# A change to a kernel

A Trainium2 kernel in raw Bass. Each change is traced through the code before it is run; then its result is given, and at the end why.

## The inputs

The reference program's inputs, by name, type and shape:

~~~text
x: float32 [50000, 128]
src: int32 [25000]
dst: int32 [25000]
edge_attr_32: float32 [25000, 32]
L0_gnn_W1: float32 [128, 256]
L0_gnn_b1: float32 [256]
L0_gnn_Wf1: float32 [256, 256]
L0_gnn_bf1: float32 [256]
L0_gnn_Wf2: float32 [256, 256]
L0_gnn_bf2: float32 [256]
L0_gnn_W2: float32 [256, 128]
L0_gnn_b2: float32 [128]
L1_gnn_Wq: float32 [128, 128]
L1_gnn_bq: float32 [128]
L1_gnn_Wk: float32 [128, 128]
L1_gnn_bk: float32 [128]
L1_gnn_Wv: float32 [128, 128]
L1_gnn_bv: float32 [128]
L1_gnn_We: float32 [32, 128]
L1_gnn_Wskip: float32 [128, 128]
L1_gnn_bskip: float32 [128]
L1_gnn_W1: float32 [128, 128]
L1_gnn_b1: float32 [128]
L1_gnn_W2: float32 [128, 128]
L1_gnn_b2: float32 [128]
~~~

## The kernel

This version passes the check below. Parts that the changes do not touch are left out, as marked.

~~~python
import concourse.bass as bass
from concourse import mybir
F32 = mybir.dt.float32
F32R = mybir.dt.float32r
BF16 = mybir.dt.bfloat16
I32 = mybir.dt.int32
ALU = mybir.AluOpType
ACT = mybir.ActivationFunctionType
AX = mybir.AxisListType
P = 128
NODES, EDGES = 50000, 25000
D, H2 = 128, 256
HEADS, HC, ED = 4, 32, 32
TE = -(-EDGES // P)
TL = -(-(-(-NODES // P) - TE) // 8) * 8
# ... lines 16 to 23 left out
def skewed(eng, count, steps, ring=4):
    most = max(lag for lag, _ in steps)
    head = -(-(most + ring) // ring) * ring
    turns = (count - head) // ring
    def turn(t, residue):
        for lag, body in steps:
            j = t - lag
            if not isinstance(j, int) or 0 <= j < count:
                body(j, (residue - lag) % ring)
    if turns < 1:
        for t in range(count + most):
            turn(t, t % ring)
        return
    for t in range(head):
        turn(t, t % ring)
    end = head + ring * turns
    with eng.Fori(head, end - ring + 1, ring) as i:
        for c in range(ring):
            turn(i + c, c)
    for t in range(end, count + most):
        turn(t, t % ring)
# ... lines 45 to 48 left out
class Counts:
    def __init__(self):
        self.total = {}
    def phase(self, count, rates, ring=4):
        return Phase(self, count, rates, ring)
class Phase:
    def __init__(self, counts, count, rates, ring):
        self.counts, self.count, self.ring = counts, count, ring
# ... lines 57 to 65 left out
    def at(self, name, j, n=None):
        rate = self.rate[name]
        return j * rate + (self.base.get(name, 0) + (rate if n is None else n))
    def ring_at(self, name, j, s, back=0):
        rate = self.rate[name + "*"]
        return (j - s) * (rate // self.ring) + (self.base.get(name + str(s), 0) + rate * (1 - back))
# ... lines 72 to 106 left out
    def at(self, name, b, q, n=None):
        r = self.rates[name]
        own = r[q] if n is None else n
        late = sum(x for x, e in zip(r, self.early) if not e)
        if isinstance(b, int) and b == 0:
            return self.base.get(name, 0) + sum(x for x, e in zip(r[:q], self.early) if e) + own
        if isinstance(b, int) and b == self.blocks:
            before = sum(x for x, e in zip(r[:q], self.early) if not e)
        else:
            before = sum(r[:q])
        return b * sum(r) + (self.base.get(name, 0) - late + before + own)
# ... lines 118 to 132 left out
def gnn_kernel(nc, a, out):
    tensors = {}
    def sb(name, shape, dt=F32):
        return nc.alloc_sbuf_tensor(name, list(shape), dt)
# ... lines 137 to 142 left out
    S = Sems()
    counts = Counts()
# ... lines 145 to 157 left out
    ident = sb("ident", [P, P])
# ... lines 159 to 180 left out
    psum = [nc.alloc_psum_tensor(f"bank{i}", [P, 512], F32) for i in range(8)]
# ... lines 182 to 191 left out
def prepare(nc, a, S, counts, m):
    ident, lead, carry, psum = m["ident"], m["lead"], m["carry"], m["psum"]
    from contextlib import ExitStack
    ctx = ExitStack()
    def sb(name, shape, dt=F32):
        return ctx.enter_context(nc.sbuf_tensor(name, list(shape), dt))
    with ctx:
# ... lines 199 to 209 left out
        part = sb("part", [P, 1])
# ... lines 211 to 235 left out
        ph = counts.phase(turns, {"sums_in*": 16, "row_floats": 1, "sums_built": 1, "stored*": 16,
                                  "hot": 4, "counted": 4}, ring=2)
        NV = [0]
        with nc.Block() as block:
            @block.sync
            def _(sp):
# ... lines 242 to 245 left out
                for lo in (0, FILL):
                    sp.dma_start(m["x_tab"][lo:lo + SLOTS, :].rearrange("(p n) c -> p n c", p=P),
                                 zeros[:].unsqueeze(1).to_broadcast([P, TE, XW])).then_inc(S["cleared"], 16)
# ... lines 249 to 255 left out
                def store(j, s):
                    sp.wait_ge(S["sums_built"], ph.at("sums_built", j))
                    sp.dma_start(m["sum_tab"][bass.ds(j * 4, 4), :, :].rearrange("t p f -> p t f"),
                                 sums[:, s, :, :]).then_inc(S["stored%d" % s], 16)
                skewed(sp, turns, [(0, rows), (1, store)], ring=2)
                for s in range(2):
                    sp.wait_ge(S["stored%d" % s], ph.ring_end("stored", s))
                sp.wait_ge(S["cleared"], 48)
            @block.gpsimd
            def _(pool):
# ... lines 266 to 268 left out
                nc.gpsimd.memset(ident[:], 0.0).then_inc(S["filled"], 1)
# ... lines 270 to 285 left out
            def _(dve):
# ... lines 287 to 308 left out
                def floats(j, s):
                    dve.wait_ge(S["sums_in%d" % s], ph.ring_at("sums_in", j, s))
                    if not isinstance(j, int) or j >= 2:
                        dve.wait_ge(S["stored%d" % s], ph.ring_at("stored", j, s, back=1))
# ... lines 313 to 343 left out
        with nc.Block() as block:
# ... lines 345 to 402 left out
            def _(pe):
# ... lines 404 to 411 left out
                for k in range(4):
                    w = TN // 4
                    nc.tensor.transpose(psum[7][0:w, k * P:(k + 1) * P], pos_f[:, k * w:(k + 1) * w],
                                        ident[:]).then_inc(S["pos_turned"], 1)
# ... lines 416 to 426 left out
        with nc.Block() as block:
            @block.sync
            def _(sp):
                def load(j, s):
                    if not isinstance(j, int) or j >= 4:
                        sp.wait_ge(S["scattered%d" % s], px.ring_at("scattered", j, s, back=1))
                    sp.dma_start(x_in[:, s, :, 0:D], a["x"].rearrange("(t p) c -> p t c", p=P)[:, bass.ds(j * 4, 4), :]
                                 ).then_inc(S["own_in%d" % s], 16)
                skewed(sp, turns, [(0, load)])
            @block.vector
            def _(dve):
                def fill(j, s):
                    if not isinstance(j, int) or j >= 4:
                        dve.wait_ge(S["scattered%d" % s], px.ring_at("scattered", j, s, back=1))
# ... lines 441 to 446 left out
            def _(pool):
                def scatter(j, s):
                    pool_wait(pool, S["x_row"], px.at("x_row", j), S["apart"])
                    pool_wait(pool, S["own_in%d" % s], px.ring_at("own_in", j, s), S["apart"])
# ... lines 451 to 460 left out
    def at(index, t):
        return bass.IndirectOffsetOnAxis(ap=index[:, t:t + 1], axis=0)
# ... lines 463 to 496 left out
def split_weights(nc, a, S, m):
    parts = [("w1", 1, H2, "L0_gnn_W1"), ("wf1", 2, H2, "L0_gnn_Wf1"), ("wf2", 2, H2, "L0_gnn_Wf2"),
             ("w2", 2, D, "L0_gnn_W2")]
    with nc.sbuf_tensor("b_rest", [P, H2], F32) as b_rest:
        with nc.Block() as block:
            @block.sync
            def _(sp):
# ... lines 504 to 506 left out
                for name, key, width in (("b1", "L0_gnn_b1", H2), ("bf1", "L0_gnn_bf1", H2),
                                         ("bf2", "L0_gnn_bf2", H2), ("b2", "L0_gnn_b2", D)):
                    sp.dma_start(m[name][:], a[key].partition_broadcast(P)).then_inc(S["biases_in"], 16)
                sp.wait_ge(S["biases_in"], 64)
            @block.scalar
            def _(act):
# ... lines 513 to 515 left out
                last.then_inc(S["w_hi"], 1)
                act.wait_ge(S["biases_in"], 64)
                nc.scalar.activation(m["bf2_parts"][:], m["bf2"][:], ACT.Copy).then_inc(S["b_hi"], 1)
            @block.vector
            def _(dve):
                dve.wait_ge(S["weights_in"], 64)
                dve.wait_ge(S["w_hi"], 1)
# ... lines 523 to 533 left out
                nc.vector.tensor_scalar(b_rest[:], b_rest[:], m["ident"][:, 1:2], None, ALU.mult
                                        ).then_inc(S["b_split"], 1)
# ... lines 536 to 538 left out
def product(nc, out, hi, lo, w_hi, w_lo, ks, bias=None):
    n, last = 0, None
# ... lines 541 to 545 left out
        last = nc.tensor.matmul(out, bias[0][:], bias[1][:], start=False, stop=True)
# ... lines 547 to 549 left out
        last = nc.tensor.matmul(out, x(k), w[:, k, :], start=(k == 0), stop=(k == ks - 1))
    return last
def local_pass(nc, a, S, counts, m):
    from contextlib import ExitStack
    ctx = ExitStack()
    def sb(name, shape, dt=F32):
        return ctx.enter_context(nc.sbuf_tensor(name, list(shape), dt))
# ... lines 557 to 564 left out
    psum, ident = m["psum"], m["ident"]
    v = nc.vector
    split_weights(nc, a, S, m)
    with ctx:
# ... lines 569 to 577 left out
        x_hi = sb("lx_hi", [P, 4, 2, H2], F32R)
        x_lo = sb("lx_lo", [P, 4, 2, H2], F32R)
# ... lines 580 to 608 left out
        ph = StaggerPhase(counts, blocks, early, rates)
# ... lines 610 to 634 left out
        def bank(b, q):
# ... lines 636 to 639 left out
        with nc.Block() as block:
# ... lines 641 to 678 left out
            def _(sp):
                def load(b, q, odd):
# ... lines 681 to 686 left out
                    sp.dma_start(x_in[:, h, :, :], m["x_tab"].rearrange("(t p) c -> p t c", p=P)[:, tiles(b, q), :]
                                 ).then_inc(S[f"own_in{h}"], 16)
# ... lines 689 to 714 left out
                for odd in range(2):
                    for g in range(G):
                        h = odd * G + g
                        sp.wait_ge(S[f"stored{h}"], counts.total[f"stored{h}"])
                        sp.wait_ge(S[f"stored_too{h}"], counts.total[f"stored_too{h}"])
            @block.tensor
            def _(pe):
                def turn(b, q, odd):
                    c, h = layer[q], odd * G + group[q]
                    if c == 0:
                        pe.wait_ge(S[f"own_in{h}"], landed(f"own_in{h}", block_of(b, q), odd, 1, 1))
# ... lines 726 to 728 left out
                    if prev:
                        pe.wait_ge(S["low"], ph.at("low", *prev))
# ... lines 731 to 735 left out
                    last.then_inc(S["turned"], 1)
                def multiply(b, q, odd):
                    c, n = layer[q], bank(b, q)
                    pe.wait_ge(S["high"], ph.at("high", b, q))
                    pe.wait_ge(S["low"], ph.at("low", b, q))
# ... lines 741 to 751 left out
                    last.then_inc(S["product"], 1)
                staggered(pe, blocks, Q, early, [(0, turn), (2, multiply)])
            @block.scalar
            def _(act):
                def high(b, q, odd):
                    n = H2 if layer[q] == 0 else 2 * H2
                    k = bank(b, q)
                    act.wait_ge(S["turned"], ph.at("turned", b, q))
                    prev = ph.back(b, q, 4)
                    if prev:
                        act.wait_ge(S["product"], ph.at("product", *prev))
                    nc.scalar.activation(x_hi[:, k].rearrange("p k n -> p (k n)")[:, 0:n], psum[k][:, 0:n],
                                         ACT.Copy).then_inc(S["high"], 1)
# ... lines 765 to 797 left out
            def _(dve):
# ... lines 799 to 807 left out
                def low(b, q, odd):
                    n = H2 if layer[q] == 0 else 2 * H2
                    k = bank(b, q)
                    dve.wait_ge(S["high"], ph.at("high", b, q))
                    v.tensor_tensor(x_lo[:, k].rearrange("p k n -> p (k n)")[:, 0:n], psum[k][:, 0:n],
                                    x_hi[:, k].rearrange("p k n -> p (k n)")[:, 0:n].bitcast(F32),
                                    ALU.subtract).then_inc(S["low"], 1)
# ... lines 815 to 834 left out
                def take(b, q, odd):
# ... lines 836 to 838 left out
                    stored = [0, 2, 4, 6, 8, 9] if store_class(c) == 0 else [1, 3, 5, 7]
                    at, blk = stored.index(c), block_of(b, q)
                    name = out_name(h, store_class(c))
                    if at > 0:
                        dve.wait_ge(S[name], landed(name, blk, odd, len(stored), at))
                    elif not isinstance(blk, int) or blk >= 2:
                        dve.wait_ge(S[name], landed(name, blk - 2, odd, len(stored), len(stored)))
                    if kind[c] == "end":
# ... lines 847 to 851 left out
                        dve.wait_ge(S["product"], ph.at("product", b, q))
                        v.scalar_tensor_tensor(out, y, b_scale, rest[:, h, :, :], ALU.mult, ALU.add
                                               ).then_inc(S["taken"], 1)
                    elif kind[c] == "last":
                        dve.wait_ge(S["rest_set"], ph.at("rest_set", b, q))
                        dve.wait_ge(S["product"], ph.at("product", b, q))
# ... lines 858 to 867 left out
                    else:
                        if c == 0:
                            v.tensor_copy(m["node_of"][:, tiles(b, q)], x_in[:, h, :, D])
                        dve.wait_ge(S["product"], ph.at("product", b, q))
# ... lines 872 to 877 left out
    def sb(name, shape, dt=F32):
        t = ctx.enter_context(nc.sbuf_tensor(name, list(shape), dt))
        m[name] = t
        return t
# ... lines 882 to 907 left out
def coupled_stage(nc, S, counts, m, kind, r, source, target, others):
    first, mid, end, final = (kind == k for k in ("first", "mid", "end", "last"))
    normed = first or mid
    rooted = normed or final
    pairs = TE // 2
# ... lines 913 to 916 left out
    v, psum, ident = nc.vector, m["psum"], m["ident"]
    own, rows, sums, y, u, rest = (m[n] for n in ("c_own", "c_rows", "c_sums", "y", "c_u", "c_rest"))
    xt, ss, inv = (m[n] for n in ("c_xt", "c_ss", "c_inv"))
# ... lines 920 to 922 left out
    ph = counts.phase(pairs, {
        "gathered*": 32, "own_in*": 16, "sums_in*": 16,
        "others_in*": 16 * len(others), "scaled": 2 if first else 0, "carried": 2, "summed": 2,
        "own_scaled": 1 if first else 0, "u_set": 1, "turned": 1, "copied": 1,
        "product": 1, "taken": 1, "rest_set": n_rest, "squared": 1 if normed else 0,
        "chain": 2 if final else 0, "clamped": 1 if rooted else 0,
# ... lines 929 to 931 left out
    def past(j, n):
        return not isinstance(j, int) or j >= n
# ... lines 934 to 937 left out
    with nc.Block() as block:
        @block.sync
        def _(sp):
            def load(j, s):
# ... lines 942 to 947 left out
                if first:
                    sp.dma_start(own[:, s, :, 0:XW], tiles(m["xo_tab"], j, XW)).then_inc(S[f"own_in{s}"], 16)
                else:
                    sp.dma_start(own[:, s, :, :], tiles(source, j, H2)).then_inc(S[f"own_in{s}"], 16)
# ... lines 952 to 963 left out
        def _(pool):
            def gather(j, s):
# ... lines 966 to 968 left out
                for i in range(2):
# ... lines 970 to 973 left out
                    ).then_inc(S[f"gathered{s}"], 16)
# ... lines 975 to 987 left out
        def _(pe):
            def add_up(i):
                def step(j, s):
                    pe.wait_ge(S["carried"], ph.at("carried", j, i + 1))
                    if i == 0:
                        pe.wait_ge(S[f"sums_in{s}"], ph.ring_at("sums_in", j, s))
# ... lines 994 to 998 left out
            def turn(j, s):
                pe.wait_ge(S["u_set"], ph.at("u_set", j))
                if past(j, 2):
                    pe.wait_ge(S["copied"], ph.at("copied", j - 2))
# ... lines 1003 to 1006 left out
                last.then_inc(S["turned"], 1)
            def multiply(j, s):
                pe.wait_ge(S["copied"], ph.at("copied", j))
# ... lines 1010 to 1014 left out
                last.then_inc(S["product"], 1)
            skewed(pe, pairs, [(0, add_up(0)), (2, turn), (0, add_up(1)), (3, multiply)])
        @block.scalar
        def _(act):
            n = ks * H2
            def copy(j, s):
                act.wait_ge(S["turned"], ph.at("turned", j))
                if past(j, 2):
                    act.wait_ge(S["product"], ph.at("product", j - 2))
                nc.scalar.activation(xt[:, s % 2].rearrange("p k n -> p (k n)")[:, 0:n], psum[2 + s % 2][:, 0:n],
                                     ACT.Copy).then_inc(S["copied"], 1)
# ... lines 1026 to 1039 left out
            def store(j, s):
                act.wait_ge(S[done], ph.at(done, j))
                act.dma_start(tiles(target, j, wout), y[:, s, :, 0:wout]).then_inc(S[f"stored{s}"], 16)
# ... lines 1043 to 1049 left out
            for s in range(4):
                act.wait_ge(S[f"stored{s}"], ph.ring_end("stored", s))
        @block.vector
        def _(dve):
# ... lines 1054 to 1057 left out
            def carry_on(i):
                p0 = (0, 96)[i]
                def step(j, s):
                    if i == 0:
                        dve.wait_ge(S[f"gathered{s}"], ph.ring_at("gathered", j, s))
# ... lines 1063 to 1077 left out
                    v.scalar_tensor_tensor(rows[p0:p0 + 32, s, i, 0:win], before,
                                           m["carry"][p0:p0 + 32, bass.ds(j * 2 + i, 1)],
# ... lines 1080 to 1082 left out
            def add_own(j, s):
                dve.wait_ge(S["summed"], ph.at("summed", j))
                dve.wait_ge(S[f"own_in{s}"], ph.ring_at("own_in", j, s))
                if past(j, 2):
                    dve.wait_ge(S["turned"], ph.at("turned", j - 2))
                if first:
                    v.tensor_copy(dinv[:, bass.ds(j * 2, 2)], own[:, s, :, D + 1])
                    v.tensor_copy(m["node_of"][:, bass.ds(j * 2, 2)], own[:, s, :, D])
                    root_deg, least = (m[n][:, bass.ds(j * 2, 2)] for n in ("c_root_deg", "c_least"))
# ... lines 1092 to 1100 left out
                for i in range(2):
                    last = v.scalar_tensor_tensor(
                        u[:, s % 2, i, 0:win], psum[s % 2][:, i * win:(i + 1) * win],
                        m["lead"][:, bass.ds(j * 2 + i, 1)],
                        u[:, s % 2, i, 0:win] if first else own[:, s, i, :], ALU.mult, ALU.add)
                last.then_inc(S["u_set"], 1)
            def add_rest(j, s):
                dve.wait_ge(S[f"others_in{s}"], ph.ring_at("others_in", j, s))
# ... lines 1109 to 1113 left out
                if final:
                    rest_step(v.tensor_tensor(pr[:, :, 0:D], zs[0][:, s, :, 0:D],
                                              m["b2"][:].unsqueeze(1).to_broadcast([P, 2, D]), ALU.add))
# ... lines 1117 to 1120 left out
                else:
                    rest_step(v.tensor_scalar(pr, zs[3][:, s, :, :], -1 / 3, None, ALU.mult))
                    for n, c in enumerate((1 / 3, 2 / 3, 0.5)):
                        dve.wait_ge(S["rest_set"], ph.at("rest_set", j, count[0]))
                        rest_step(v.scalar_tensor_tensor(pr, zs[n][:, s, :, :], c, pr, ALU.mult, ALU.add))
                if end:
                    dve.wait_ge(S["rest_set"], ph.at("rest_set", j, count[0]))
                    for i in range(2):
                        last = v.scalar_tensor_tensor(pr[:, i, :], m[f"bf2_{r}"][:], dinv[:, bass.ds(j * 2 + i, 1)],
                                                      pr[:, i, :], ALU.mult, ALU.add)
                    last.then_inc(S["rest_set"], 1)
            def take(j, s):
                bank, pr = psum[4 + s % 2], rest[:, s % 2, :, :]
                if past(j, 4):
                    dve.wait_ge(S[f"stored{s}"], ph.ring_at("stored", j, s, back=1))
                if normed:
                    dve.wait_ge(S["product"], ph.at("product", j))
                    for i in range(2):
                        last = v.scalar_tensor_tensor(y[:, s, i, :], bank[:, i * H2:(i + 1) * H2],
                                                      dinv[:, bass.ds(j * 2 + i, 1)], m[{"first": "b1", "mid": "bf1"}[kind]][:],
# ... lines 1141 to 1144 left out
                dve.wait_ge(S["product"], ph.at("product", j))
                by = scale_ if end else dinv
                for i in range(2):
                    last = v.scalar_tensor_tensor(y[:, s, i, 0:wout], bank[:, i * wout:(i + 1) * wout],
                                                  by[:, bass.ds(j * 2 + i, 1)], pr[:, i, 0:wout], ALU.mult, ALU.add)
# ... lines 1150 to 1157 left out
                        last = v.bn_aggr(m["c_mv"][:, s, i, :], m["stats"][:, s, i, :])
                    last.then_inc(S["chain"], 1)
            def clamp(j, s):
                if final:
                    dve.wait_ge(S["chain"], ph.at("chain", j))
                    v.tensor_scalar(ss[:, s, :], m["c_mv"][:, s, :, 1], LN_EPS, None, ALU.add
                                    ).then_inc(S["clamped"], 1)
                else:
                    dve.wait_ge(S["squared"], ph.at("squared", j))
                    if first:
                        dve.wait_ge(S["rows_known"], ph.at("rows_known", j))
                    v.tensor_tensor(ss[:, s, :], ss[:, s, :], m["c_least"][:, bass.ds(j * 2, 2)], ALU.max
                                    ).then_inc(S["clamped"], 1)
            def normalise(j, s):
                dve.wait_ge(S["inverted"], ph.at("inverted", j))
                for i in range(2):
                    last = v.tensor_scalar(y[:, s, i, 0:D], y[:, s, i, 0:D], m["c_mv"][:, s, i, 0:1],
                                           inv[:, s, i:i + 1], ALU.subtract, ALU.mult)
                last.then_inc(S["done"], 1)
            steps = [(0, carry_on(0)), (1, add_own), (0, carry_on(1)), (4, take)]
            if not normed:
                steps.insert(1, (4, add_rest))
            if rooted:
                steps.insert(len(steps) - 1, (5, clamp))
            if final:
                steps.append((ready, normalise))
            skewed(dve, pairs, steps)
def attention(nc, a, S, counts, m):
    from contextlib import ExitStack
    ctx = ExitStack()
    def sb(name, shape, dt=F32):
        t = ctx.enter_context(nc.sbuf_tensor(name, list(shape), dt))
        m[name] = t
        return t
# ... lines 1192 to 1198 stand in the diff
        sb("b_skip", [P, 1])
        sb("b_up", [P, 1])
        sb("b_down", [P, 1])
        sb("neg_half", [P, 2])
        scores(nc, a, S, counts, m)
        shares_beside_far(nc, a, S, counts, m)
        finish_coupled(nc, S, counts, m)
def scores(nc, a, S, counts, m):
    from contextlib import ExitStack
    ctx = ExitStack()
    def sb(name, shape, dt=F32):
# ... lines 1210 to 1223 stand in the diff
        al = sb("a_al", [P, 4, 2, HEADS])
        with nc.Block() as block:
            @block.sync
# ... lines 1227 to 1236 stand in the diff
                for name, key in (("b_skip", "bskip"), ("b_up", "b1"), ("b_down", "b2")):
# ... lines 1238 to 1246 stand in the diff
                                 values[:, s, :, :]).then_inc(S[f"stored{s}"], 16)
# ... lines 1248 to 1254 stand in the diff
                def gather(j, s):
                    if past(j, 4):
                        pool_wait(pool, S["turned"], ph.at("turned", j - 4), S["apart"])
                        pool_wait(pool, S[f"gathered{s}"], ph.ring_at("gathered", j, s, back=1), S["apart"])
                    for n, which in enumerate((m["src_row"], m["dst_row"])):
                        for i in range(2):
                            t = j * 2 + i
                            pool.indirect_dma_start(
                                out=rows[:, s, n * 2 + i, :], out_offset=None, in_=m["x1_tab"],
                                in_offset=bass.IndirectOffsetOnAxis(ap=which[:, t:t + 1], axis=0)
                            ).then_inc(S[f"gathered{s}"], 16)
                for j in range(pairs):
# ... lines 1267 to 1295 stand in the diff
            def _(act):
                def copy(j, s):
# ... lines 1298 to 1304 stand in the diff
                        act.wait_ge(S[f"stored{s}"], ph.ring_at("stored", j, s, back=1))
                    for i in range(2):
                        last = nc.scalar.activation(values[:, s, i, :], psum[2 + 2 * (s % 2) + i][:, D:2 * D], ACT.Copy)
                    last.then_inc(S["values"], 1)
                    if past(j, 2):
                        act.wait_ge(S["weighed"], ph.at("weighed", j - 2))
                    for i in range(2):
# ... lines 1312 to 1321 stand in the diff
                        last = v.tensor_tensor(weighed[:, s % 2, i, :], psum[2 + 2 * (s % 2) + i][:, 0:D],
                                               query[:, s % 2, i, :], ALU.mult)
                    last.then_inc(S["weighed"], 1)
                    dve.wait_ge(S["weighed"], ph.at("weighed", j))
                    v.tensor_reduce(al[:, s, :, :].rearrange("p i h -> p (i h)"),
                                    weighed[:, s % 2, :, :].rearrange("p i (h c) -> p (i h) c", c=HC),
                                    AX.X, ALU.add).then_inc(S["alpha"], 1)
# ... lines 1329 to 1335 stand in the diff
            if 0 <= t - start < count:
                body(t - start)
def shares_beside_far(nc, a, S, counts, m):
    from contextlib import ExitStack
    ctx = ExitStack()
    def sb(name, shape, dt=F32):
        return ctx.enter_context(nc.sbuf_tensor(name, list(shape), dt))
    far, pairs, half = TL // 2, TE // 2, TE // 2
    BEGIN = 18
    total = max(far + 8, BEGIN + pairs + 8)
    wide = D + HEADS
    w = SLOTS // 32
    v, psum, ident = nc.vector, m["psum"], m["ident"]
    fp = counts.phase(far, {"far_in*": 16, "others_in*": 16, "turned": 1,
                            "copied": 1, "skip": 1, "skip_set": 1, "up": 1, "up_set": 1, "down": 1,
                            "down_set": 1, "sum": 1, "back": 1, "y": 1, "stats": 2, "var": 1,
                            "inverse": 1, "done": 1, "scattered*": 32})
    ph = counts.phase(pairs, {"own_in*": 16, "sums_in*": 16, "weighed": 1, "carried": 2, "summed": 2,
                              "den": 3, "shared": 1, "stored*": 16})
    x1 = m["x1_tab"].rearrange("(t p) c -> p t c", p=P)
    def by_tile(line, odd):
        return line.rearrange("h (j o p) -> j o h p", o=2, p=P)[:, odd, :, :]
    with ctx:
        ids_i = sb("r_ids_i", [P, 3, w], I32)
        ids = sb("r_ids", [P, 3, w])
        starts = sb("r_starts", [P, w])
        ends = sb("r_ends", [P, w])
        al = sb("r_al", [P, w])
        up_to = sb("r_up_to", [P, w])
        run_max = sb("run_max", [P, w])
        pair = sb("r_pair", [P, 2])
        row = sb("r_row", [2, P])
        row0 = sb("r_row0", [1, 3, P + 1])
        side = sb("r_side", [P, 2])
# ... lines 1370 to 1379 left out
        xt = sb("fl_xt", [P, 2, 2 * P])
# ... lines 1381 to 1389 left out
        with nc.Block() as block:
            @block.sync
            def _(sp):
# ... lines 1393 to 1418 left out
                def load(j):
# ... lines 1420 to 1422 left out
                    sp.dma_start(v_in[:, s, :, :], m["v_tab"].rearrange("(t p) c -> p t c", p=P)[:, j * 2:j * 2 + 2, :]
                                 ).then_inc(S[f"own_in{s}"], 16)
                    sp.dma_start(sums[:, s, :, :], m["sum_tab"][j * 2:j * 2 + 2, :, :].rearrange("t p f -> p t f")
                                 ).then_inc(S[f"sums_in{s}"], 16)
                def store(j):
                    sp.wait_ge(S["shared"], ph.at("shared", j))
                    sp.dma_start(m["agg_tab"].rearrange("(t p) c -> p t c", p=P)[:, j * 2:j * 2 + 2, :],
                                 agg[:, j % 4, :, :]).then_inc(S[f"stored{j % 4}"], 16)
                def far_load(j):
                    s = j % 4
                    if j >= 4:
                        sp.wait_ge(S["turned"], fp.at("turned", j - 4))
# ... lines 1435 to 1441 left out
                in_turns(total, [(0, far, far_load), (0, 1, ids_load), (2, 1, line_store), (3, 1, line_load),
                                 (7, 1, row_move(0)), (11, 1, row_move(1)), (14, 1, max_store), (15, 1, max_load),
                                 (BEGIN - 2, pairs, load), (BEGIN + 4, pairs, store), (5, far, far_again)])
                for s in range(4):
                    sp.wait_ge(S[f"stored{s}"], ph.ring_end("stored", s))
            @block.gpsimd
            def _(pool):
# ... lines 1449 to 1452 left out
                def scatter(j):
                    pool.wait_ge(S["done"], fp.at("done", j))
                    for i in range(2):
                        t = TE + j * 2 + i
                        pool.indirect_dma_start(
                            out=m["out"], in_=y[:, j % 4, i, :], in_offset=None,
                            out_offset=bass.IndirectOffsetOnAxis(ap=m["node_of"][:, t:t + 1], axis=0),
# ... lines 1460 to 1464 left out
            def _(pe):
                def alpha_turn(_):
                    for odd in range(2):
                        for h in range(HEADS):
                            last = nc.tensor.transpose(psum[odd][0:half, h * P:(h + 1) * P], m["alpha"][:, odd::2, h],
                                                       ident[:])
                    last.then_inc(S["r_alpha"], 1)
                def pair_turn(d):
                    def step(_):
                        pe.wait_ge(S["r_pair"], d + 1)
                        nc.tensor.transpose(psum[0][0:2, 0:P], pair[:], ident[:]).then_inc(S["r_turned"], 1)
                    return step
                def side_turn(d):
                    def step(_):
                        pe.wait_ge(S["r_side"], d + 1)
                        nc.tensor.transpose(psum[1][:, 0:1], row0[0:1, 2, 0:P], ident[0:1, 0:1]).then_inc(S["r_back"], 1)
# ... lines 1481 to 1490 left out
                def add_up(i):
                    def step(j):
                        s = j % 4
                        pe.wait_ge(S["carried"], ph.at("carried", j, i + 1))
                        if i == 0:
                            pe.wait_ge(S[f"sums_in{s}"], ph.ring_at("sums_in", j, s))
# ... lines 1497 to 1501 left out
                def turn(j):
                    s = j % 4
                    pe.wait_ge(S[f"far_in{s}"], fp.ring_at("far_in", j, s))
                    if j >= 1:
                        pe.wait_ge(S["copied"], fp.at("copied", j - 1))
# ... lines 1507 to 1509 left out
                    last.then_inc(S["turned"], 1)
                def skip_(j):
                    pe.wait_ge(S["copied"], fp.at("copied", j))
# ... lines 1513 to 1541 left out
            def _(act):
                def line_copy(_):
                    act.wait_ge(S["r_alpha"], 1)
                    nc.scalar.activation(lines[:, 0, :, :].rearrange("j h p -> j (h p)"), psum[0][0:half, 0:HEADS * P],
                                         ACT.Copy).then_inc(S["r_lined"], 1)
# ... lines 1547 to 1550 left out
                def copy(j):
                    act.wait_ge(S["turned"], fp.at("turned", j))
                    if j >= 2:
                        act.wait_ge(S["skip"], fp.at("skip", j - 2))
                    nc.scalar.activation(xt[:, j % 2, :], psum[2][:, 0:2 * P], ACT.Copy
                                         ).then_inc(S["copied"], 1)
# ... lines 1557 to 1577 left out
            def _(dve):
# ... lines 1579 to 1598 left out
                def blocks(d):
                    def step(_):
                        gate, values, result = of(d)
# ... lines 1602 to 1606 left out
                        v.tensor_reduce(pair[:, 1:2], gate[:], AX.X, ALU.min).then_inc(S["r_pair"], 1)
# ... lines 1608 to 1628 left out
                def within(d):
                    def step(_):
                        gate, values, result = of(d)
# ... lines 1632 to 1643 left out
                def subtract(_):
                    dve.wait_ge(S["r_max_turned"], 1)
                    for odd in range(2):
                        v.tensor_tensor(m["alpha"][:, odd::2, :], m["alpha"][:, odd::2, :],
                                        psum[odd][:, 0:HEADS * half].rearrange("p (h j) -> p j h", h=HEADS),
                                        ALU.subtract).then_inc(S["r_less"], 1)
                def weigh(j):
# ... lines 1651 to 1653 left out
                    dve.wait_ge(S[f"own_in{s}"], ph.ring_at("own_in", j, s))
# ... lines 1655 to 1660 left out
                    v.tensor_copy(rows[:, s, :, D:wide], m["alpha"][:, j * 2:j * 2 + 2, :]).then_inc(S["weighed"], 1)
                def carry_on(i):
                    p0 = (0, 96)[i]
                    def step(j):
                        s = j % 4
                        dve.wait_ge(S["weighed"], ph.at("weighed", j))
# ... lines 1667 to 1680 left out
                def divide(j):
                    s = j % 4
                    dve.wait_ge(S["summed"], ph.at("summed", j))
                    if j >= 4:
                        dve.wait_ge(S[f"stored{s}"], ph.ring_at("stored", j, s, back=1))
                    bank = psum[s % 2][:, 0:2 * wide].rearrange("p (i n) -> p i n", i=2)
                    v.tensor_scalar(den[:, s, :, :], bank[:, :, D:wide], DEN_EPS, None, ALU.add).then_inc(S["den"], 1)
# ... lines 1688 to 1705 left out
                def norm(j):
                    s = j % 4
                    dve.wait_ge(S["back"], fp.at("back", j))
                    dve.wait_ge(S[f"others_in{s}"], fp.ring_at("others_in", j, s))
                    if j >= 4:
                        dve.wait_ge(S[f"scattered{s}"], fp.ring_at("scattered", j, s, back=1))
# ... lines 1712 to 1736 left out
def finish_coupled(nc, S, counts, m):
    from contextlib import ExitStack
    ctx = ExitStack()
    def sb(name, shape, dt=F32):
        return ctx.enter_context(nc.sbuf_tensor(name, list(shape), dt))
    pairs = TE // 2
    v, psum, ident = nc.vector, m["psum"], m["ident"]
    ph = counts.phase(pairs, {"own_in*": 16, "sums_in*": 16, "others_in*": 16, "turned": 1,
                              "copied": 1, "skip": 1, "skip_set": 1, "up": 1, "up_set": 1, "down": 1,
                              "down_set": 1, "sum": 1, "back": 1, "y": 1, "stats": 2, "var": 1,
                              "inverse": 1, "done": 1, "scattered*": 32})
    def past(j, n):
        return not isinstance(j, int) or j >= n
    with ctx:
# ... lines 1751 to 1753 left out
        xt = sb("fc_xt", [P, 2, 2 * P])
# ... lines 1755 to 1765 left out
        with nc.Block() as block:
            @block.sync
            def _(sp):
                def load(j, s):
                    if past(j, 4):
                        sp.wait_ge(S["skip"], ph.at("skip", j - 4))
                    sp.dma_start(x_in[:, s, :, :], x1[:, bass.ds(j * 2, 2), :]).then_inc(S[f"own_in{s}"], 16)
                    sp.dma_start(agg[:, s, :, :], m["agg_tab"].rearrange("(t p) c -> p t c", p=P)[
                        :, bass.ds(j * 2, 2), :]).then_inc(S[f"sums_in{s}"], 16)
# ... lines 1775 to 1797 left out
            def _(pe):
                def turn(j, s):
                    pe.wait_ge(S[f"own_in{s}"], ph.ring_at("own_in", j, s))
                    if past(j, 2):
                        pe.wait_ge(S["copied"], ph.at("copied", j - 2))
                    for i in range(2):
                        last = nc.tensor.transpose(psum[s % 2][:, i * P:(i + 1) * P], x_in[:, s, i, :], ident[:])
                    last.then_inc(S["turned"], 1)
                def skip_(j, s):
                    pe.wait_ge(S["copied"], ph.at("copied", j))
# ... lines 1808 to 1811 left out
                    pe.wait_ge(S[f"sums_in{s}"], ph.ring_at("sums_in", j, s))
# ... lines 1813 to 1858 left out
            def _(dve):
                def copy(j, s):
                    dve.wait_ge(S["turned"], ph.at("turned", j))
                    if past(j, 2):
                        dve.wait_ge(S["skip"], ph.at("skip", j - 2))
                    v.tensor_copy(xt[:, s % 2, :], psum[s % 2][:, 0:2 * P]).then_inc(S["copied"], 1)
# ... lines 1865 to 1870 left out
                def norm(j, s):
                    dve.wait_ge(S["back"], ph.at("back", j))
                    dve.wait_ge(S[f"others_in{s}"], ph.ring_at("others_in", j, s))
                    if past(j, 4):
                        dve.wait_ge(S[f"scattered{s}"], ph.ring_at("scattered", j, s, back=1))
# ... lines 1876 to 1912 left out
        "edge_attr": np.concatenate([tiles(attr, 0).reshape(SLOTS, ED), np.ones((SLOTS, 1), attr.dtype)], 1).T,
# ... lines 1914 to 1926 left out
~~~

## The check

Each version is built for the chip and then run in the instruction-level simulator with its race detector on. The run must end, and the outputs must be finite and agree with the reference within bounds. A version can fail by a data race, a semaphore race, a deadlock, NaN or inf, wrong values, a read of memory that it has not written, or a refusal by the build. The simulator fills memory that was never written with NaN and refuses most reads of bytes that still belong to an earlier tile.

## Change 1, to the kernel above

~~~diff
--- before.py
+++ after.py
@@ -1192,7 +1192,6 @@
     with ctx:
         sb("alpha", [P, TE, HEADS])
         sb("w_kvq", [P, 3 * D])
-        sb("w_edge", [ED + 1, 3 * D])
         sb("w_skip", [P, D])
         sb("w_up", [P, D])
         sb("w_down", [P, D])
@@ -1210,14 +1209,26 @@
         return ctx.enter_context(nc.sbuf_tensor(name, list(shape), dt))
     pairs = TE // 2
     v, psum, ident = nc.vector, m["psum"], m["ident"]
-    ph = counts.phase(pairs, {"gathered*": 64, "own_in*": 16, "turned": 1, "copied": 1,
-                              "product": 1, "query": 1, "values": 1, "weighed": 1, "alpha": 1, "stored*": 16})
+    ph = counts.phase(pairs, {"gathered*": 64, "own_in*": 48, "turned": 1, "copied": 1,
+                              "product": 1, "query": 1, "values": 1, "weighed": 1, "alpha": 1, "stored*": 16,
+                              "low": 1, "edge_high": 1, "edge_low": 1})
     def past(j, n):
         return not isinstance(j, int) or j >= n
     with ctx:
         rows = sb("a_rows", [P, 4, 4, D])
-        edge = sb("a_edge", [ED + 1, 4, 2 * P])
-        xt = sb("a_xt", [P, 2, 4 * P])
+        K = 3 * ED + 2
+        edge = sb("a_edge", [3 * ED, 4, 2 * P])
+        edge_parts = sb("a_edge_parts", [K, 4, 2 * P], F32R)
+        w_edge = sb("a_w_edge", [K, 3 * D])
+        w_edge_hi = sb("a_w_edge_hi", [K, 3 * D], F32R)
+        w_edge_lo = sb("a_w_edge_lo", [K, 3 * D])
+        w_edge_parts = sb("a_w_edge_parts", [K, 3 * D], F32R)
+        w_hi = sb("a_w_hi", [P, 3 * D], F32R)
+        w_lo = sb("a_w_lo", [P, 3 * D], F32R)
+        is_rest = sb("a_is_rest", [P, 1])
+        not_rest = sb("a_not_rest", [P, 1])
+        x_hi = sb("a_x_hi", [P, 2, 4 * P], F32R)
+        x_lo = sb("a_x_lo", [P, 2, 4 * P], F32R)
         query = sb("a_q", [P, 2, 2, D])
         values = sb("a_v", [P, 4, 2, D])
         weighed = sb("a_w", [P, 2, 2, D])
@@ -1227,10 +1238,13 @@
             def _(sp):
                 for n, key in enumerate(("Wk", "Wv", "Wq")):
                     sp.dma_start(m["w_kvq"][:, n * D:(n + 1) * D], a["L1_gnn_" + key]).then_inc(S["a_weights"], 16)
+                sp.wait_ge(S["a_zeros"], 1)
                 for n in range(2):
-                    sp.dma_start(m["w_edge"][0:ED, n * D:(n + 1) * D], a["L1_gnn_We"]).then_inc(S["a_weights"], 16)
+                    for part in range(3):
+                        sp.dma_start(w_edge[part * ED:(part + 1) * ED, n * D:(n + 1) * D], a["L1_gnn_We"]
+                                     ).then_inc(S["a_weights"], 16)
                 for n, key in enumerate(("bk", "bv", "bq")):
-                    sp.dma_start(m["w_edge"][ED:ED + 1, n * D:(n + 1) * D], a["L1_gnn_" + key].unsqueeze(0)
+                    sp.dma_start(w_edge[3 * ED:K, n * D:(n + 1) * D], a["L1_gnn_" + key].partition_broadcast(2)
                                  ).then_inc(S["a_weights"], 16)
                 for name, key in (("w_skip", "Wskip"), ("w_up", "W1"), ("w_down", "W2")):
                     sp.dma_start(m[name][:], a["L1_gnn_" + key]).then_inc(S["a_weights"], 16)
@@ -1238,9 +1252,10 @@
                     sp.dma_start(m[name][:], a["L1_gnn_" + key].unsqueeze(1)).then_inc(S["a_weights"], 16)
                 def load(j, s):
                     if past(j, 4):
-                        sp.wait_ge(S["product"], ph.at("product", j - 4))
-                    sp.dma_start(edge[:, s, :], a["edge_attr"][:, bass.ds(j * (2 * P), 2 * P)]
-                                 ).then_inc(S[f"own_in{s}"], 16)
+                        sp.wait_ge(S["edge_low"], ph.at("edge_low", j - 4))
+                    for part in range(3):
+                        sp.dma_start(edge[part * ED:(part + 1) * ED, s, :],
+                                     a["edge_attr"][0:ED, bass.ds(j * (2 * P), 2 * P)]).then_inc(S[f"own_in{s}"], 16)
                 def store(j, s):
                     sp.wait_ge(S["values"], ph.at("values", j))
                     sp.dma_start(m["v_tab"].rearrange("(t p) c -> p t c", p=P)[:, bass.ds(j * 2, 2), :],
@@ -1248,7 +1263,7 @@
                 skewed(sp, pairs, [(0, load), (5, store)])
                 for s in range(4):
                     sp.wait_ge(S[f"stored{s}"], ph.ring_end("stored", s))
-                sp.wait_ge(S["a_weights"], 224)
+                sp.wait_ge(S["a_weights"], 288)
             @block.gpsimd
             def _(pool):
                 nc.gpsimd.memset(m["neg_half"][:], -0.5).then_inc(S["a_constants"], 1)
@@ -1267,29 +1282,30 @@
                     gather(j, j % 4)
             @block.tensor
             def _(pe):
-                pe.wait_ge(S["a_weights"], 224)
-                pe.wait_ge(S["a_zeros"], 1)
+                pe.wait_ge(S["a_split"], 4)
                 def turn(j, s):
                     pe.wait_ge(S[f"gathered{s}"], ph.ring_at("gathered", j, s))
                     if past(j, 2):
-                        pe.wait_ge(S["copied"], ph.at("copied", j - 2))
+                        pe.wait_ge(S["low"], ph.at("low", j - 2))
                     for i in range(4):
                         last = nc.tensor.transpose(psum[s % 2][:, i * P:(i + 1) * P], rows[:, s, i, :], ident[:])
                     last.then_inc(S["turned"], 1)
                 def multiply(j, s):
-                    pe.wait_ge(S["copied"], ph.at("copied", j))
-                    pe.wait_ge(S[f"own_in{s}"], ph.ring_at("own_in", j, s))
+                    pe.wait_ge(S["low"], ph.at("low", j))
+                    pe.wait_ge(S["edge_low"], ph.at("edge_low", j))
                     if past(j, 2):
                         pe.wait_ge(S["values"], ph.at("values", j - 2))
                         pe.wait_ge(S["weighed"], ph.at("weighed", j - 2))
                     for i in range(2):
                         bank = psum[2 + 2 * (s % 2) + i]
-                        nc.tensor.matmul(bank[:, 0:3 * D], edge[:, s, i * P:(i + 1) * P], m["w_edge"][:],
+                        nc.tensor.matmul(bank[:, 0:3 * D], edge_parts[:, s, i * P:(i + 1) * P], w_edge_parts[:],
                                          start=True, stop=False)
-                        nc.tensor.matmul(bank[:, 0:2 * D], xt[:, s % 2, i * P:(i + 1) * P], m["w_kvq"][:, 0:2 * D],
-                                         start=False, stop=False)
-                        last = nc.tensor.matmul(bank[:, 2 * D:3 * D], xt[:, s % 2, (2 + i) * P:(3 + i) * P],
-                                                m["w_kvq"][:, 2 * D:3 * D], start=False, stop=True)
+                        for x, w in ((x_hi, w_hi), (x_hi, w_lo), (x_lo, w_hi)):
+                            nc.tensor.matmul(bank[:, 0:2 * D], x[:, s % 2, i * P:(i + 1) * P], w[:, 0:2 * D],
+                                             start=False, stop=False)
+                        for n, (x, w) in enumerate(((x_hi, w_hi), (x_hi, w_lo), (x_lo, w_hi))):
+                            last = nc.tensor.matmul(bank[:, 2 * D:3 * D], x[:, s % 2, (2 + i) * P:(3 + i) * P],
+                                                    w[:, 2 * D:3 * D], start=False, stop=(n == 2))
                     last.then_inc(S["product"], 1)
                 skewed(pe, pairs, [(0, turn), (1, multiply)])
             @block.scalar
@@ -1298,7 +1314,12 @@
                     act.wait_ge(S["turned"], ph.at("turned", j))
                     if past(j, 2):
                         act.wait_ge(S["product"], ph.at("product", j - 2))
-                    nc.scalar.activation(xt[:, s % 2, :], psum[s % 2][:], ACT.Copy).then_inc(S["copied"], 1)
+                    nc.scalar.activation(x_hi[:, s % 2, :], psum[s % 2][:], ACT.Copy).then_inc(S["copied"], 1)
+                def edge_high(j, s):
+                    act.wait_ge(S[f"own_in{s}"], ph.ring_at("own_in", j, s))
+                    if past(j, 4):
+                        act.wait_ge(S["product"], ph.at("product", j - 4))
+                    nc.scalar.activation(edge_parts[0:3 * ED, s, :], edge[:, s, :], ACT.Copy).then_inc(S["edge_high"], 1)
                 def take(j, s):
                     act.wait_ge(S["product"], ph.at("product", j))
                     if past(j, 4):
@@ -1312,10 +1333,40 @@
                         last = nc.scalar.activation(query[:, s % 2, i, :], psum[2 + 2 * (s % 2) + i][:, 2 * D:3 * D],
                                                     ACT.Copy, scale=HC ** -0.5)
                     last.then_inc(S["query"], 1)
-                skewed(act, pairs, [(0, copy), (1, take)])
+                act.wait_ge(S["a_weights"], 288)
+                nc.scalar.activation(w_hi[:], m["w_kvq"][:], ACT.Copy).then_inc(S["a_high"], 1)
+                nc.scalar.activation(w_edge_hi[:], w_edge[:], ACT.Copy).then_inc(S["a_high"], 1)
+                skewed(act, pairs, [(0, edge_high), (0, copy), (1, take)])
             @block.vector
             def _(dve):
-                v.memset(m["w_edge"][0:ED, 2 * D:3 * D], 0.0).then_inc(S["a_zeros"], 1)
+                v.memset(w_edge[0:3 * ED, 2 * D:3 * D], 0.0).then_inc(S["a_zeros"], 1)
+                v.tensor_reduce(is_rest[:], ident[:, 2 * ED:3 * ED], AX.X, ALU.add).then_inc(S["a_split"], 1)
+                dve.wait_ge(S["a_split"], 1)
+                v.tensor_tensor(is_rest[:], is_rest[:], ident[:, K - 1:K], ALU.add).then_inc(S["a_split"], 1)
+                dve.wait_ge(S["a_split"], 2)
+                v.tensor_scalar(not_rest[:], is_rest[:], -1.0, 1.0, ALU.mult, ALU.add)
+                for s in range(4):
+                    v.tensor_scalar(edge_parts[3 * ED:K, s, :].rearrange("p (i c) -> p i c", c=P),
+                                    ident[3 * ED:K, :].unsqueeze(1).to_broadcast([2, 2, P]), 0.0, 1.0,
+                                    ALU.mult, ALU.add)
+                dve.wait_ge(S["a_weights"], 288)
+                dve.wait_ge(S["a_high"], 2)
+                v.tensor_tensor(w_lo[:], m["w_kvq"][:], w_hi[:].bitcast(F32), ALU.subtract)
+                v.tensor_tensor(w_edge_lo[:], w_edge[:], w_edge_hi[:].bitcast(F32), ALU.subtract)
+                v.tensor_scalar(w_edge[:], w_edge_hi[:].bitcast(F32), not_rest[0:K, :], None, ALU.mult
+                                ).then_inc(S["a_split"], 1)
+                dve.wait_ge(S["a_split"], 3)
+                v.scalar_tensor_tensor(w_edge_parts[:], w_edge_lo[:], is_rest[0:K, :], w_edge[:], ALU.mult, ALU.add
+                                       ).then_inc(S["a_split"], 1)
+                def low(j, s):
+                    dve.wait_ge(S["copied"], ph.at("copied", j))
+                    v.tensor_tensor(x_lo[:, s % 2, :], psum[s % 2][:], x_hi[:, s % 2, :].bitcast(F32), ALU.subtract
+                                    ).then_inc(S["low"], 1)
+                def edge_low(j, s):
+                    dve.wait_ge(S["edge_high"], ph.at("edge_high", j))
+                    mid = edge_parts[ED:2 * ED, s, :]
+                    v.tensor_tensor(mid, edge[ED:2 * ED, s, :], mid.bitcast(F32), ALU.subtract
+                                    ).then_inc(S["edge_low"], 1)
                 def weigh(j, s):
                     dve.wait_ge(S["query"], ph.at("query", j))
                     for i in range(2):
@@ -1329,7 +1380,7 @@
                 def keep(j, s):
                     dve.wait_ge(S["alpha"], ph.at("alpha", j))
                     v.tensor_copy(m["alpha"][:, bass.ds(j * 2, 2), :], al[:, s, :, :])
-                skewed(dve, pairs, [(1, weigh), (3, keep)])
+                skewed(dve, pairs, [(0, edge_low), (0, low), (1, weigh), (3, keep)])
 def in_turns(total, steps):
     for t in range(total):
         for start, count, body in steps:
~~~

### Trace

1. The hunks in order.
   - `w_edge` leaves `attention`'s list and becomes a local of `scores`.
   - `ph` changes: `own_in*` goes 16 to 48, and `low`, `edge_high`, `edge_low` are new at rate 1.
   - Buffers: `edge` becomes [96, 4, 256]. New are `edge_parts`, four `w_edge*` of [98, 384], `w_hi`, `w_lo`, `is_rest`, `not_rest`, `x_hi`, `x_lo`; `xt` goes.
   - SP: a wait on `a_zeros`, six `L1_gnn_We` loads, two-row bias loads, three edge loads per pair, `load` waits `edge_low`, the end waits 288.
   - PE: waits `a_split` 4; `turn` waits `low`; `multiply` waits `low` and `edge_low`, with seven matmuls per bank.
   - ACT: `a_weights` 288, two weight roundings, `edge_high`, and `copy` into `x_hi`.
   - DVE: row masks, ones rows, weight splitting, `low`, `edge_low`.

2. Weight counts. The loads are 3 (k, v, q) + 2·3 + 3 biases + 3 matrices + 3 columns = 18, and 18·16 = 288. The old count was 14·16 = 224. Every 288 is right.

3. Own counts. Three DMAs of 16 give 48 per slot visit. `ring_at` gives (j-s)·12 + base + 48: for s=0, j=0 needs 48 and j=4 needs 96. Could loads of j=4 feed j=0's wait? `load(4)` waits `edge_low(0)`, which waits `edge_high(0)`, which had already waited for the full 48. That closes it.

4. Row contents. K = 98. `w_edge[0:96, 0:256]` comes from three copies of We, `w_edge[0:96, 256:384]` from the memset, and rows 96 and 97 from `partition_broadcast(2)` of all three biases. No byte is left unwritten.
   ACT reads all of `w_edge` after `a_weights` 288. The memset is covered too, because SP waits `a_zeros` before issuing the later DMAs that the 288 needs.

5. Arithmetic. `ident[:, 64:96]` summed gives 1 on rows 64 to 95, and adding `ident[:, 97:98]` gives row 97.
   Final weights are hi on rows 0–63 and 96, and the rest on rows 64–95 and 97. Edge rows are hi, then `edge - hi`, then hi, then ones. The product is hi·hi + lo·hi + hi·lo plus both bias pieces. Columns 2D:3D get zero edge weights, as the query needs. The values are right.

6. Operand legality. `edge_parts[96:98]` starts at partition 96 and `mid` at 32 with 32 rows. Both SBUF inputs of `edge_low` start in quadrant 1, so the two-quadrant hang in the Trainium skill's VectorE page does not apply. The ones rows are 0·ident + 1 with ident finite. Matmul operands are F32R on both sides, and the splits read through `.bitcast(F32)`. Outputs are 384, 256 or 128 columns, all within a bank's 512.

7. The `x_hi`, `x_lo` ring. `copy(2)` overwrites slot 0 after `product(0)`; `multiply(0)` had waited `low(0)`, so DVE's read of `x_hi` is over as well. `low(2)` waits `copied(2)`, so it follows `product(0)` too. PE's `turn(2)` overwrites `psum[0]` after `low(0)`, which itself followed `copied(0)`: ACT and DVE never meet in that bank. A middle j=100 (slot 0) repeats this with `low(98)` and `product(98)`. The last trip, j=97 if EDGES=25000 gives TE=196 and pairs=98, uses slot 1 with `low(95)` in the same way.

8. The edge ring. The j=100 named in step 7 lies beyond pairs=98; j=50 is the proper middle trip, with `low(48)`. For edges, `edge_high(4)` waits `product(0)`, and `multiply(0)` had waited `edge_low(0)`. `load(4)` writes `edge` slot 0 after `edge_low(0)`, which follows ACT's read. Ordered.

9. Deadlock? At t=2, PE's `turn(2)` needs `low(0)`; ACT's `edge_high(2)` needs only loads, and `copy(2)` needs `product(0)`, issued by PE at t=1. `multiply(0)` needs `low(0)`, `edge_low(0)` and `a_split` 4. The prologue chain runs DVE memset, SP loads, ACT roundings, DVE splits, PE. SP issues all 18 loads before entering its loop. `take(4)` needs `store(0)`, which SP issues at t=5 after `load(5)`, needing `edge_low(1)`. No cycle.

10. PSUM accumulation. The first matmul covers 0:384 with `start=True`; the six others add inside those columns. Completion of the last matmul covers the others, since the TensorE page has MATMULs complete in program order.

11. DVE prologue, same-engine dependences. The increments of `a_split` are: reduce (1), add (2), the multiply into `w_edge` (3), the final sum (4).
    - `is_rest` is written in place by the add, and `not_rest` reads it after a wait for 2. Closed.
    - `w_edge` and `w_edge_lo` are read by the final sum after a wait for 3. Closed, the latter because its writer stands ahead of the incrementing instruction on an in-order queue.
    - `w_edge` is read by the subtract and overwritten by the next instruction; ACT's read is covered by `a_high` 2.
    - `not_rest` is written by `v.tensor_scalar(not_rest[:], is_rest[:], -1.0, 1.0, ALU.mult, ALU.add)`, which carries no `then_inc`. It is read as a pointer scalar in `v.tensor_scalar(w_edge[:], w_edge_hi[:].bitcast(F32), not_rest[0:K, :], None, ALU.mult`.

12. Does any wait stand between that write and read which proves the write complete? Between them are four ones-row writes, `dve.wait_ge(S["a_weights"], 288)`, `dve.wait_ge(S["a_high"], 2)` and two subtracts. `a_weights` depends on DVE only through `a_zeros`, raised by the memset ahead of the masks. `a_high` depends only on `a_weights`. The wait for `a_split` 3 comes after the read, and the increment to 3 is the reader's own. Nothing orders the write with the read except queue position.

13. Is queue position enough? The VectorE page of the Trainium skill says that the pipeline drain does not make a same-engine read-after-write safe, naming a [P,1] operand read stale; it also says that one intervening DVE op removed the stale read when measured. Six ops stand between here, so the chip's value is probably right. The check, however, looks for ordering, and the kernel itself puts semaphore waits on such DVE pairs: `dve.wait_ge(S["weighed"], ph.at("weighed", j))` before its own reduce, and `a_split` 1, 2 and 3 here. Those pairs are adjacent ones, so whether distance excuses the read is not settled by the printed lines.

14. Space. Growth is about 15.5 KiB per partition: `edge_parts` 4, edge weights +4.5, `w_hi` and `w_lo` 3, the x pair +4. The resident total is in left-out lines and cannot be formed.

15. Weighing. Counts, values, rings, banks and waits between engines close. The one open access is `not_rest`, written by DVE with no increment and read by DVE with no wait that its completion feeds. It is met in the prologue on every run. The forecast is a data race on `not_rest`; the remaining chance of a pass is that six intervening in-order instructions satisfy the detector.

Verdict before the run: it fails with a data race (chance of passing: 36 in 100).

### Result

The version failed with a data race.

~~~text
RaceCondition: Single-core race (core 0)
READ(a_not_rest) without proper synchronization with prior op WRITE(a_not_rest) which is DVE instruction #14103, but this READ is only synchronized with DVE instructions through #14102.
Prior Instruction I-41880 : DVE TensorScalarPtr wait:S[a_split]>=2 out=[dt.float32@a_not_rest_set:[[1, 128], [1, 1]]] in=[dt.float32@a_is_rest_set:[[1, 128], [1, 1]], -1, 1] op0=AluOpType.mult reverse0=False op1=AluOpType.add reverse1=False apply_transpose=False is_tensor_scalar_addr=False is_scalar_tensor_tensor=False is_tensor_tensor_scan=False negate_second_output=False 
Current Instruction I-41889 : DVE TensorScalarPtr out=[dt.float32@a_w_edge_set:[[384, 98], [1, 384]]] in=[dt.float32@a_w_edge_hi_set:[[384, 98], [1, 384]], dt.float32@a_not_rest_set:[[1, 98], [1, 1]]] op0=AluOpType.mult reverse0=False op1=AluOpType.bypass reverse1=False apply_transpose=False is_tensor_scalar_addr=False is_scalar_tensor_tensor=False is_tensor_tensor_scan=False negate_second_output=False  update:S[a_split]++1
~~~

## Trying a fix

Step 12 found it. The prior write, DVE #14103, is the `not_rest` write without `then_inc`. The current instruction, the multiply into `w_edge`, reads `a_not_rest` while synchronised only through #14102, the `is_rest` add that raises `a_split` to 2. The read needs the write's own count.

~~~diff
--- before.py
+++ after.py
@@ -1283,5 +1283,5 @@
             @block.tensor
             def _(pe):
-                pe.wait_ge(S["a_split"], 4)
+                pe.wait_ge(S["a_split"], 5)
                 def turn(j, s):
                     pe.wait_ge(S[f"gathered{s}"], ph.ring_at("gathered", j, s))
@@ -1345,5 +1345,5 @@
                 v.tensor_tensor(is_rest[:], is_rest[:], ident[:, K - 1:K], ALU.add).then_inc(S["a_split"], 1)
                 dve.wait_ge(S["a_split"], 2)
-                v.tensor_scalar(not_rest[:], is_rest[:], -1.0, 1.0, ALU.mult, ALU.add)
+                v.tensor_scalar(not_rest[:], is_rest[:], -1.0, 1.0, ALU.mult, ALU.add).then_inc(S["a_split"], 1)
                 for s in range(4):
                     v.tensor_scalar(edge_parts[3 * ED:K, s, :].rearrange("p (i c) -> p i c", c=P),
@@ -1354,7 +1354,8 @@
                 v.tensor_tensor(w_lo[:], m["w_kvq"][:], w_hi[:].bitcast(F32), ALU.subtract)
                 v.tensor_tensor(w_edge_lo[:], w_edge[:], w_edge_hi[:].bitcast(F32), ALU.subtract)
+                dve.wait_ge(S["a_split"], 3)
                 v.tensor_scalar(w_edge[:], w_edge_hi[:].bitcast(F32), not_rest[0:K, :], None, ALU.mult
                                 ).then_inc(S["a_split"], 1)
-                dve.wait_ge(S["a_split"], 3)
+                dve.wait_ge(S["a_split"], 4)
                 v.scalar_tensor_tensor(w_edge_parts[:], w_edge_lo[:], is_rest[0:K, :], w_edge[:], ALU.mult, ALU.add
                                        ).then_inc(S["a_split"], 1)
~~~

The `not_rest` write now raises `a_split` to 3 and its reader waits for 3. The multiply raises it to 4, the final sum waits for 4 and raises it to 5, and PE waits for 5, so no reader starts a stage early. No buffer is added. The new risk is a miscount, which the five increments exclude; a fault later in `scores` that the early stop hid remains possible. Chance of passing: 84 in 100.

The patched version failed with a data race.

~~~text
RaceCondition: Single-core race (core 0)
WRITE(a_w_edge) without proper synchronization with prior op READ(a_w_edge) which is DVE instruction #14109, but this WRITE is only synchronized with DVE instructions through #14103.
Prior Instruction I-41888 : DVE TensorTensor out=[dt.float32@a_w_edge_lo_set:[[384, 98], [1, 384]]] in=[dt.float32@a_w_edge_set:[[384, 98], [1, 384]], dt.float32@a_w_edge_hi_set:[[384, 98], [1, 384]]] op=AluOpType.subtract 
Current Instruction I-41890 : DVE TensorScalarPtr wait:S[a_split]>=3 out=[dt.float32@a_w_edge_set:[[384, 98], [1, 384]]] in=[dt.float32@a_w_edge_hi_set:[[384, 98], [1, 384]], dt.float32@a_not_rest_set:[[1, 98], [1, 1]]] op0=AluOpType.mult reverse0=False op1=AluOpType.bypass reverse1=False apply_transpose=False is_tensor_scalar_addr=False is_scalar_tensor_tensor=False is_tensor_tensor_scan=False negate_second_output=False  update:S[a_split]++1
~~~

### A second try, on top of the first

The first cause was right and its fault is gone; this hidden one now shows. DVE #14109, the prior operation, is the subtract that reads `w_edge` for `w_edge_lo` without `then_inc`. The current multiply overwrites `w_edge`, synchronised only through #14103, the `not_rest` write. Counting from it, the four ones-row writes are #14104 to #14107, the `w_lo` subtract is #14108 and this one is #14109. Step 11 passed this write after read on queue position, which the detector does not accept. The repair gives the subtract a count that the multiply waits for: 4. The multiply then raises 5, and the final sum waits for 5 and raises 6. In the rings, `copied` and `edge_high` already carry `product` of the earlier use of the slot, so they need no change.

~~~diff
--- before.py
+++ after.py
@@ -1283,5 +1283,5 @@
             @block.tensor
             def _(pe):
-                pe.wait_ge(S["a_split"], 5)
+                pe.wait_ge(S["a_split"], 6)
                 def turn(j, s):
                     pe.wait_ge(S[f"gathered{s}"], ph.ring_at("gathered", j, s))
@@ -1353,9 +1353,10 @@
                 dve.wait_ge(S["a_high"], 2)
                 v.tensor_tensor(w_lo[:], m["w_kvq"][:], w_hi[:].bitcast(F32), ALU.subtract)
-                v.tensor_tensor(w_edge_lo[:], w_edge[:], w_edge_hi[:].bitcast(F32), ALU.subtract)
-                dve.wait_ge(S["a_split"], 3)
+                v.tensor_tensor(w_edge_lo[:], w_edge[:], w_edge_hi[:].bitcast(F32), ALU.subtract
+                                ).then_inc(S["a_split"], 1)
+                dve.wait_ge(S["a_split"], 4)
                 v.tensor_scalar(w_edge[:], w_edge_hi[:].bitcast(F32), not_rest[0:K, :], None, ALU.mult
                                 ).then_inc(S["a_split"], 1)
-                dve.wait_ge(S["a_split"], 4)
+                dve.wait_ge(S["a_split"], 5)
                 v.scalar_tensor_tensor(w_edge_parts[:], w_edge_lo[:], is_rest[0:K, :], w_edge[:], ALU.mult, ALU.add
                                        ).then_inc(S["a_split"], 1)
~~~

The multiply now starts only after the subtract has raised `a_split` to 4, which also lies behind the `not_rest` write. Six increments match PE's wait for 6, and the final sum waits for 5. No space is added. No other unordered overwrite shows in the new prologue, and the ring steps close through `product`. What remains is a fault in the loop or in numerics that neither run reached. Chance of passing: 88 in 100.

The patched version passed the check.

The run confirms that both reported orderings close under the check; it was not run on a chip. The patch cures both faults and gives up only the freedom of the multiply to start before the subtract completes. In try 1, "The read needs the write's own count" is too strict: `w_lo` passes on a later DVE increment. In try 2, "on queue position" is not in step 11, which gives no reason.

## Why change 1 failed

The message of the first run decides: queue position on VectorE does not, for this check, order a read after a write. The VectorE page agrees that the drain is no fence. The second message extends this to an overwrite after a read. Before the change neither pair existed: DVE's setup was one memset, which PE awaited through `a_zeros`.

On a chip the read was probably right: that page measured that one intervening DVE op removes the stale read, and six stand here. That is a measurement, not a guarantee, and this kernel's chip behaviour is not run.

The trace in hindsight. Steps 11 to 13 decided it, by finding the missing increment and the read that no wait covers. Step 7 is false in "A middle j=100 (slot 0)": 25000 edges give TE=196 and pairs=98, so the last j is 97, as step 8 corrects. Step 13 left open whether distance excuses the read; the first run settles that six intervening ops do not satisfy the checker. Step 11 named the overwrite of `w_edge` after the subtract's read but left it open within DVE; the second run reported it, and the patched version orders it. Step 15 is therefore false in "The one open access is `not_rest`": the overwrite of `w_edge` was open too. Step 14 rested on left-out lines for the total.

To carry over. When a change adds instructions on VectorE that use one another's results or buffers, check that each result read later on that engine is followed by an increment, its own or that of a later compute instruction on the queue (as for `w_edge_lo` here), that a wait before the read covers, or by an explicit drain before the read. Check in the same way each buffer that is overwritten after a read on that engine. Intervening instructions and waits that do not rest on the earlier access do not stand in for it in this check.
